# A change to a kernel

A Trainium2 kernel in raw Bass. Each change is traced through the code before it is run; then its result is given, and at the end why.

## The inputs

From the reference program:

~~~python
kernel_name = 'mk_sandwich_d2_jaxref_r8_cc9c5e'
~~~

The reference program's inputs, by name, type and shape:

~~~text
L0_attn_x: float32 [4, 1024, 128]
L0_attn_qkv_w: float32 [128, 384]
L0_attn_qkv_b: float32 [384]
L0_attn_out_w: float32 [128, 128]
L0_attn_out_b: float32 [128]
L0_attn_g_attn: float32 [128]
L0_attn_b_attn: float32 [128]
L0_attn_g1: float32 [128]
L0_attn_b1: float32 [128]
L0_attn_g2: float32 [128]
L0_attn_b2: float32 [128]
L0_attn_w_ctx: float32 [128, 128]
L0_attn_w_x: float32 [128, 128]
L0_attn_b_inl: float32 [128]
L0_attn_ff_w1: float32 [128, 512]
L0_attn_ff_b1: float32 [512]
L0_attn_ff_w2: float32 [512, 128]
L0_attn_ff_b2: float32 [128]
L0_ffn_Wg: float32 [128, 8]
L0_ffn_bg: float32 [8]
L0_ffn_W1: float32 [8, 128, 512]
L0_ffn_b1: float32 [8, 512]
L0_ffn_W2: float32 [8, 512, 128]
L0_ffn_b2: float32 [8, 128]
L1_attn_norm_w: float32 [128]
L1_attn_norm_b: float32 [128]
L1_attn_in_proj_w: float32 [128, 512]
L1_attn_conv_w: float32 [256, 4]
L1_attn_conv_b: float32 [256]
L1_attn_x_proj_w: float32 [256, 96]
L1_attn_dt_proj_w: float32 [64, 256]
L1_attn_dt_proj_b: float32 [256]
L1_attn_A_log: float32 [256, 16]
L1_attn_D_param: float32 [256]
L1_attn_out_proj_w: float32 [256, 128]
L1_ffn_g_info: float32 [12, 2, 128]
L1_ffn_W_qkv: float32 [128, 384]
L1_ffn_W_proj: float32 [128, 128]
L1_ffn_b_proj: float32 [128]
~~~

## The kernel

This version passes the check below. Parts that the changes do not touch are left out, as marked.

~~~python
from contextlib import ExitStack
import concourse.bass as bass
from concourse import mybir
F32 = mybir.dt.float32
BF16 = mybir.dt.bfloat16
I32 = mybir.dt.int32
ALU = mybir.AluOpType
ACT = mybir.ActivationFunctionType
AX = mybir.AxisListType
P = 128
B, S, D = 4, 1024, 128
CH = 512
H, HD = 16, 8
SCALE = float(HD) ** -0.5
GH = 4
GROUPS = B * H // GH
# ... lines 17 to 24 left out
QT = S // P
REG = 5
XQ = 32
FF = 512
E = 8
# ... lines 30 to 36 left out
                  ("moe_b2", E), ("norm_w", 1), ("norm_b", 1), ("conv_w", CI * KC), ("conv_b", CI), ("dt_b", CI),
                  ("A_log", CI * DS), ("D_param", CI), ("q_gate", 1), ("proj_b", 1), ("part12", 1), ("part2", 1),
                  ("mask_mul", 1), ("mask_add", 1), ("mask_reg", 1)):
    COLS[_name] = (sum(n for _, n in COLS.values()), _n)
NCOLS = sum(n for _, n in COLS.values())
def build(nc, a, out):
# ... lines 43 to 49 stand in the diff
    dens_o, dens_x = (t.rearrange("b g (j r) n -> b (g j) r n", r=32)[:, :, HD:2 * HD, :] for t in (scratch_o, scratch_x))
    with ExitStack() as ctx:
        def sb(name, shape, dt=F32):
            return ctx.enter_context(nc.sbuf_tensor(name, shape, dt))
        phase_sems = []
        def sem(name):
# ... lines 56 to 61 left out
        x_res = sb("x_res", [P, B * S])
        h0 = sb("h0", [P, B * S])
        v_tok = sb("v_tok", [P, B * QT * D])
# ... lines 65 to 67 left out
        for name, shape, dt in (
                ("cols", [P, NCOLS], F32), ("qkv_w", [P, 3 * D], F32), ("v_bias", [P, CH], F32),
                ("out_w", [P, D], F32), ("w_ctx", [P, D], F32), ("w_x", [P, D], F32),
                ("ff_w1", [P, FF], F32), ("ff_w2", [P, FF // P, D], F32), ("Wg", [P, E], F32), ("bg", [P, CH // P * E], F32),
                ("W1", [P, E, FF], F32), ("W2", [P, E, FF // P, D], F32), ("in_proj_w", [P, 2 * DI], F32),
                ("x_proj_dt", [P, CI, DR], F32), ("x_proj_bc", [P, CI, 3 * 2 * DS], F32), ("dt_proj_w", [DR, DI], F32),
                ("out_proj_w", [P, CI, D], F32), ("qkv2_w", [P, 3 * D], F32), ("proj_w", [P, D], F32),
                ("ident", [P, P], F32), ("mean_w", [P, P], F32), ("centre_w", [P, P], F32),
                ("head_sel", [P, H], F32), ("head_back", [H, P], F32), ("sim_sum", [H, P], F32), ("iota", [P, CH // P, E], F32),
# ... lines 77 to 86 left out
        bc_parts = sb("bc_parts", [6 * DS, S], BF16)
# ... lines 88 to 93 left out
        work = sb("work", [P, NWK, S])
        ps = ctx.enter_context(nc.psum_tensor("ps", [P, 8, CH], F32))
# ... lines 96 to 111 left out
        CONV = work[:, 17:20, :].rearrange("p a n -> p (a n)")[:, 0:CI * (KC - 1 + S)].rearrange("p (i n) -> p i n", i=CI)
        def norm_sems(tag):
            return {k: sem(f"{tag}_{k}") for k in ("centred", "squared", "var", "log", "rstd", "out", "affine")}
        pair = (SQ, RSTD, [bank(c, 0) for c in range(2)], [bank(c, 3) for c in range(2)])
        def norm_pe(pe, s, n, src, ready, tiles=pair):
            sq, _, centred, var = tiles
            for c in range(len(sq)):
                ready(pe, c)
                nc.tensor.matmul(centred[c], w["centre_w"][:, :], src[c], start=True, stop=True).then_inc(s["centred"], 1)
# ... lines 121 to 123 left out
        def norm_act(act, s, n, twice=False, both=None, tiles=pair):
            sq, rstd, centred, var = tiles
            for c in range(len(rstd)):
                act.wait_ge(s["centred"], n + c)
                nc.scalar.activation(sq[c], centred[c], ACT.Square).then_inc(s["squared"], 1)
            for c in range(len(rstd)):
# ... lines 130 to 136 left out
                nc.scalar.activation(rstd[c], var[c], ACT.Ln, bias=bias, scale=scale).then_inc(s["log"], 1)
                act.wait_ge(s["log"], n + c)
                nc.scalar.activation(rstd[c], rstd[c], ACT.Exp, scale=-0.5).then_inc(s["rstd"], 1)
        def norm_dve(dve, s, n, dst, gain=None, shift=None, tiles=pair):
            _, rstd, centred, _ = tiles
            for c in range(len(rstd)):
                dve.wait_ge(s["rstd"], n + c)
                nc.vector.tensor_tensor(dst[c], centred[c], rstd[c], ALU.mult).then_inc(s["out"], 1)
                if gain:
                    dve.wait_ge(s["out"], n + c)
                    nc.vector.tensor_scalar(dst[c], dst[c], col(gain), col(shift), ALU.mult,
# ... lines 148 to 151 left out
        def qkv_pe(pe, s, n, weights, src, ready):
            for c in range(2):
                ready(pe, c)
                for i in range(2):
                    mm = nc.tensor.matmul(bank(c, 1 + i), weights[:, i * D:(i + 1) * D], src[c], start=True, stop=True)
# ... lines 157 to 161 left out
        def qkv_act(act, s, n, biased, parts):
            for c in range(2):
# ... lines 164 to 169 left out
                nc.scalar.copy(parts[c][:, 0, :, :], QK32[c]).then_inc(s["part1"], 1)
            for c in range(2):
                act.wait_ge(s["rest"], n + c)
                nc.scalar.copy(parts[c][:, 1, :, :], REST[c]).then_inc(s["part2"], 1)
        def qkv_dve(dve, s, n, b, biased, parts):
            for c in range(2):
                dve.wait_ge(s["v"], n + c)
                dst = v_tok[:, bass.ds(b * S, S)].rearrange("p (g k f) -> p g k f", g=H // GH, k=QT)[:, :, 4 * c:4 * c + 4, :]
                src = bank(c, 3).rearrange("p (k g f) -> p g k f", k=4, g=H // GH)
# ... lines 179 to 200 left out
        NB = 3
# ... lines 202 to 207 left out
        EB = [[work[:, 13 + 2 * i + pr, :].rearrange("p (a n) -> p a n", a=2) for pr in range(2)] for i in range(2)]
        EX = work[:, 18, :].rearrange("p (a n) -> p a n", a=2)
        OS = chunks(17)
        SX = work[:, 20, 0:XQ]
        ZEROS = work[:, 19, :]
        SA = [ps[:, i, :] for i in range(3)]
        SB = [ps[:, 3 + 2 * pr:5 + 2 * pr, :] for pr in range(2)]
        OB = ps[:, 7, :]
# ... lines 216 to 220 left out
        def attention(tag, causal):
            NX = 0 if causal else 1
# ... lines 223 to 232 left out
            NU = 2 * NP1
# ... lines 234 to 272 left out
            loaded = [sem(f"{tag}_loaded{p}") for p in range(NB)]
            s_xrows = [sem(f"{tag}_xrows{p}") for p in range(NB)]
            m_rows = [sem(f"{tag}_m_rows{p}") for p in range(NB)]
# ... lines 276 to 282 left out
            def sp_load(sp, gi, p):
                for j in range(GH):
                    r = RT * (j % 2)
                    sp.dma_start(KP[p][r:r + HR, j // 2, :], scratch_k[gi * GH + j, :, :]).then_inc(loaded[p], 16)
                    sp.dma_start(q_cols(p, j, 0, S)[r:r + HR, :], scratch_q[gi * GH + j, :, :]).then_inc(loaded[p], 16)
# ... lines 288 to 295 left out
            def sp_store(sp, gi, o):
# ... lines 297 to 299 left out
                else:
                    q = 1 if o else 0
                    dst = scratch_o.rearrange("b g p n -> (b g) p n")[gi, :, q * CH:(q + 1) * CH]
                    sp.dma_start(dst, OS[q]).then_inc(o_stored[o], 16)
# ... lines 304 to 312 left out
            def pe_max(pe, gi, p, k, i):
                base = gi * (NU + 1)
                if i == 0:
                    pe.wait_ge(loaded[p], k * LOAD)
                if i == NP1:
                    pe.wait_ge(sems["scores1_read"], base + NU - 1)
# ... lines 319 to 322 left out
                if pr == "x":
                    pe.wait_ge(s_xrows[p], 16 * GH)
                    pe.wait_ge(sems["scores1_read"], base + 1 + 2 * i - 1)
# ... lines 326 to 337 left out
                for par in range(2):
                    u = 2 * i + par
                    pe.wait_ge(sems["scores1_read"], base + 1 + max(0, u - 2))
                    rows = slice(RT * par, RT * par + HR)
                    dst = SA[u % 3]
                    mm = nc.tensor.matmul(dst[:, 0:width], q_cols(p, 2 * pr + par, qt * P, P)[rows, :],
                                          KP[p][rows, pr, half * CH:half * CH + width], start=True, stop=not diag)
                if diag:
                    for part in range(2):
                        for par in range(2):
                            dst = SA[(2 * i + par) % 3]
# ... lines 349 to 382 left out
            def pe_values(pe, gi, p, n):
# ... lines 384 to 400 left out
                for j in range(GH):
                    src = EB[slot_at[n]][j // 2][:, j % 2, off:CH]
                    mm = nc.tensor.matmul(OB[32 * j:32 * j + 32, off:CH], VP[p][:, kc, j, :], src,
                                          start=(kc == 0), stop=(kc == lastk[qh]))
                mm.then_inc(sems["pv_done"], 1)
            def pe_step(pe, gi, p, k, ahead):
                def maxima(items):
                    for d, i in items:
                        if d <= ahead:
                            pe_max(pe, gi + d, (p + d) % NB, k + (p + d) // NB, i)
                for n in range(NQ):
# ... lines 412 to 415 left out
                    elif ahead:
                        pe_scores(pe, gi + 1, (p + 1) % NB, k + (p + 1) // NB, n + 2 - NQ)
# ... lines 418 to 435 left out
            def act_copy(act, gi, o):
                act.wait_ge(sems["pv_done"], gi * NQ + ends[o] + 1)
                act.wait_ge(o_stored[o], gi * 16 + 16)
                dst, src = (SX, OB[:, 0:XQ]) if NX and o == 1 else (OS[1 if o else 0], OB)
                nc.scalar.copy(dst, src).then_inc(sems["o_sb"], 1)
            def dve_max(dve, gi, p, i):
# ... lines 442 to 446 left out
                for par in range(2):
                    if pr == "x":
                        dst = m_cat[:, par, 32:33]
                    else:
                        at = QT * (2 * pr + par) + qt
                        dst = m_cat[:, half, at:at + 1]
                    nc.vector.tensor_reduce(dst, SA[(2 * i + par) % 3][:, 0:width], AX.X,
# ... lines 454 to 472 left out
            def dve_step(dve, gi, p, ahead):
                for n in range(NQ):
                    for d, i in plan[2 * n] + plan[2 * n + 1]:
                        if d <= ahead:
                            dve_max(dve, gi + d, (p + d) % NB, i)
            return dict(locals())
        def run_attention(tag, causal, loads=()):
# ... lines 480 to 482 left out
            v_init, s_w2 = sem(f"{tag}_v_init"), sem(f"{tag}_w")
            s_init = [sem(f"{tag}_init{p}") for p in range(NB)]
            s_xrows = t["s_xrows"]
            with nc.Block() as block:
                @block.sync
                def _(sp):
                    for q in range(NO):
                        sp.sem_inc(t["o_stored"][q], 16)
                    for g in range(NB):
# ... lines 492 to 496 left out
                                sp.dma_start(x_cols(g, j)[r:r + 2, :], a["x_rows"]).then_inc(s_xrows[g], 16)
                    t["sp_rows"](sp, 0, 0)
                    for name in loads:
                        dst = w[name][tuple(slice(None) for _ in w[name].shape)]
                        sp.dma_start(dst, a[name]).then_inc(s_w2, 16)
                    for g in range(GROUPS):
# ... lines 503 to 514 stand in the diff
                def _(pe):
                    for i in range(NP1 + 1):
                        t["pe_max"](pe, 0, 0, 1, i)
                    for i in range(LEAD):
                        t["pe_max"](pe, 1, 1, 1, i)
                    for n in range(2):
                        t["pe_scores"](pe, 0, 0, 1, n)
                    for g in range(GROUPS):
                        t["pe_step"](pe, g, g % NB, g // NB + 1, ahead[g])
                @block.scalar
                def _(act):
                    act.preload_act_table_set("natural_log_exp_and_others")
                    for g in range(GROUPS):
                        t["act_step"](act, g, g % NB, g > 0)
                    t["act_copy"](act, GROUPS - 1, NO - 1)
                @block.vector
                def _(dve):
# ... lines 532 to 537 left out
                    for g in range(GROUPS):
                        t["dve_step"](dve, g, g % NB, ahead[g])
                def pool_v(pool, gi, p):
                    rows = v_tok[:, bass.ds(gi * (QT * GH * HD), QT * GH * HD)].rearrange(
# ... lines 542 to 544 left out
                def _(pool):
                    for p in range(1, NB):
                        pool.memset(KP[p], 1.0).then_inc(s_init[p], 1)
                    for p in range(NB):
                        pool.memset(VP[p], 0.0).then_inc(v_init, 1)
                        pool.wait_ge(v_init, 2 * p + 1)
# ... lines 551 to 556 stand in the diff
                        pool.wait_ge(sems["pv_done"], (g - NB + 1) * NQ)
                        pool_v(pool, g, g % NB)
        s_w, s_halves, s_zero = sem("s_w"), sem("s_halves"), sem("s_zero")
        s_gate, s_rows0 = [sem(f"s_gate{i}") for i in range(8)], sem("s_rows0")
        zero_tile = work[:, 1, :].bitcast(BF16)[:, 0:S]
        with nc.Block() as block:
            @block.sync
            def _(sp):
                for name in early:
                    dst = w[name][tuple(slice(None) for _ in w[name].shape)]
                    sp.dma_start(dst, a[name]).then_inc(s_w, 16)
                for name, of in halves:
                    for r in (0, RT):
                        src = a[of].rearrange("(h i) n -> i h n", h=2)
                        sp.dma_start(w[name][r:r + RT, :, :], src).then_inc(s_halves, 16)
                sp.wait_ge(s_halves, 16 * 2 * len(halves))
                sp.wait_ge(s_zero, 1)
                for b in range(B):
# ... lines 575 to 577 left out
                sp.wait_ge(s_rows0, 16 * 2 * B)
# ... lines 579 to 627 left out
        with nc.Block() as block:
            @block.sync
            def _(sp):
# ... lines 631 to 633 left out
                def load(b):
                    for c in range(2):
                        sp.wait_ge(a_free, b * 2 + c + 1)
                        sp.dma_start(XIN[c], x_dram[bass.ds(b * QT + 4 * c, 4), :, :].rearrange("t p f -> p t f")
                                     ).then_inc(a_x[c], 16)
                load(0)
                with sp.Fori(0, B // 2 - 1) as i:
                    for s in range(2):
                        b = i * 2 + s
                        load(b + 1)
                        qkv_store(sp, a_qkv, b * 2 + 1, b, a_stored[s], A_PARTS[s])
                load(B - 1)
                for s in range(2):
                    qkv_store(sp, a_qkv, (B - 2 + s) * 2 + 1, B - 2 + s, a_stored[s], A_PARTS[s])
                for s in range(2):
                    for c in range(2):
                        sp.wait_ge(a_stored[s][c], STORED * (B // 2) + 16)
            @block.tensor
            def _(pe):
                pe.sem_inc(a_free, 2)
                with pe.Fori(0, B) as b:
# ... lines 655 to 663 left out
                    def normed(pe, c):
                        pe.wait_ge(a_norm["affine"], b * 2 + c + 1)
                        pe.wait_ge(a_norm["log"], b * 2 + c + 1)
# ... lines 667 to 678 left out
            def _(dve):
                dve.sem_inc(a_centred_read, 1)
                with dve.Fori(0, B // 2) as i:
                    for s in range(2):
# ... lines 683 to 687 left out
                        for c in range(2):
# ... lines 689 to 693 left out
                            dve.wait_ge(a_norm["rstd"], n + c)
# ... lines 695 to 701 left out
            def _(pool):
                with pool.Fori(0, B) as b:
                    for c in range(2):
                        pool.wait_ge(a_copied, b * 2 + c + 1)
                        nc.gpsimd.tensor_copy(x_res[:, bass.ds(b * S + c * CH, CH)], XR[c]).then_inc(a_kept, 1)
# ... lines 707 to 709 left out
        C = 4
# ... lines 711 to 728 left out
        with nc.Block() as block:
            @block.sync
            def _(sp):
                def load(t):
                    for c in range(C):
                        src = heads_o[t * 2 + c // 2, :, :, (c % 2) * CH:(c % 2 + 1) * CH]
                        sp.dma_start(G_OL[c], src).then_inc(g_ol[c], 16)
                        src = dens_o[t * 2 + c // 2, :, :, (c % 2) * CH:(c % 2 + 1) * CH]
                        sp.dma_start(G_DEN[c], src).then_inc(g_ol[c], 16)
# ... lines 738 to 864 left out
                            nc.gpsimd.tensor_tensor(G_CW[c], G_GV[c], FACTOR, ALU.mult).then_inc(cs["scaled"], 1)
                            pool.wait_ge(cs["scaled"], t * (2 * STEPS - 2) + 2 * s + c // 2 + 1)
                            nc.gpsimd.tensor_tensor(G_CW[c], G_CW[c], G_XS[c], ALU.subtract).then_inc(cs["drag"][c], 1)
        end_phase()
        TB = B * S // P
        NBK = TB + E - 1
# ... lines 871 to 882 stand in the diff
        IOTA_E, TRI, IOTA_B, IOTA_K = cols_at(10, TB * E), cols_at(10, P, 256), cols_at(10, TB, 384), cols_at(10, NBK, 416)
        CMP = cols_at(10, E * NBK, 512)
        TRI_D = cols_at(11, P)
        GMAX, GMIN, POS, POS_I, OWNER_I = (cols_at(11, 40, 128 + 40 * i) for i in range(5))
        POS_I, OWNER_I = POS_I.bitcast(I32), OWNER_I.bitcast(I32)
        N_E, NB_E, END_E, BASE_E, OWNER = (cols_at(11, n, 328 + 40 * i) for i, n in enumerate((E, E, E, E, NBK)))
        DIAG = [cols_at(11, P, 640 + P * i) for i in range(2)]
        BIAS = cols_at(12, E * (D + M)).rearrange("p (e n) -> p e n", e=E)
        WSZ = FF + D + M
        WS = [cols_at(13, WSZ, 64 + WSZ * i) for i in range(3)]
        XB = [cols_at(15, RW, RW * i) for i in range(NX_B)]
        XT = [cols_at(16, P, 64 + P * i) for i in range(2)]
        STAT = [cols_at(16, 6, 320 + 16 * i) for i in range(3)]
        MV = [cols_at(16, 4, 368 + 16 * i) for i in range(3)]
        SLOT_I = [cols_at(16, 1, 416 + 4 * i).bitcast(I32) for i in range(4)]
        HS_M = chunks(19)
        YB = [cols_at(20, P, P * i) for i in range(4)]
        YR = [cols_at(20, P, 512 + P * i) for i in range(3)]
        m_bank = [[ps[:, 2 * c + i, :] for i in range(2)] for c in range(C)]
        m_tiles = (M_SQ, M_RSTD, [m_bank[c][0] for c in range(C)], [m_bank[c][1] for c in range(C)])
        T_PS, H_PS, Y_PS = ([ps[:, k + i, :] for i in range(2)] for k in (0, 2, 4))
        PRE_PS, CNT_PS = ps[:, 6, 0:TB * E], ps[:, 7, 0:TB * E]
        BIAS_PS = ps[:, 6:8, :].rearrange("p a n -> p (a n)")
        ln = norm_sems("m_norm")
# ... lines 907 to 913 stand in the diff
        with nc.Block() as block:
            @block.sync
# ... lines 916 to 931 stand in the diff
                    src = [x_res[:, (t * C + c) * CH:(t * C + c + 1) * CH] for c in range(C)]
                    def banks_free(pe, c):
                        if t:
                            pe.wait_ge(ms["x_tok"], (t - 1) * C + c + 1)
                            pe.wait_ge(ms["logit"], (t - 1) * C + c + 1)
                    norm_pe(pe, ln, t * C + 1, src, banks_free, tiles=m_tiles)
                    for c in range(C):
                        pe.wait_ge(ln["out"], t * C + c + 1)
                        for k in range(CH // P):
                            mm = nc.tensor.matmul(m_bank[c][1][:, k * E:(k + 1) * E], M_NRM[t][c][:, k * P:(k + 1) * P],
                                                  w["Wg"][:, :], start=True, stop=True)
                        mm.then_inc(ms["gates"], 1)
                        for k in range(CH // P):
                            mm = nc.tensor.transpose(m_bank[c][0][:, k * P:(k + 1) * P], M_NRM[t][c][:, k * P:(k + 1) * P],
                                                     w["ident"][:, :])
                        mm.then_inc(ms["turned"], 1)
                pe.wait_ge(ms["x_tok"], 2 * C)
# ... lines 949 to 952 left out
                for e in range(E):
# ... lines 954 to 956 left out
                    nc.tensor.matmul(BIAS_PS[:, e * D:(e + 1) * D], ONES[:, 0:P], DIAG[e % 2], start=True,
                                     stop=True).then_inc(ms["bias_ps"], 1)
                def turn(i):
                    pe.wait_ge(xb_in[i % NX_B], 16 * (i // NX_B + 1))
                    if i >= 2:
                        pe.wait_ge(ms["xt"], i - 1)
                    nc.tensor.transpose(T_PS[i % 2][:, 0:P], XB[i % NX_B][:, 0:D], w["ident"][:, :]).then_inc(ms["block_t"], 1)
                turn(0)
                pe.wait_ge(ms["owner"], 1)
                for i in range(NBK + 1):
                    if i < NBK:
# ... lines 968 to 975 left out
                    if i + 1 < NBK:
                        turn(i + 1)
                    if i:
                        k = i - 1
                        owner = pe.value_load(OWNER_I[0:1, k:k + 1], min_val=0, max_val=E - 1)
                        pe.wait_ge(ms["relu"], M * (k + 1))
                        if k >= 2:
                            pe.wait_ge(ms["y_sb"], k - 1)
                        for m in range(M):
                            mm = nc.tensor.matmul(Y_PS[k % 2][:, 0:D], HS_M[k % 2][:, m * P:(m + 1) * P],
                                                  w["W2"][:, bass.ds(owner, 1), m, :].rearrange("p a d -> p (a d)"),
                                                  start=(m == 0), stop=(m == M - 1))
                        mm.then_inc(ms["out"], 1)
                for k in range(TB // 4):
                    pe.wait_ge(fetched[k], 64)
                    if k >= 4:
                        pe.wait_ge(ms["added"], k - 3)
                    for j in range(4):
                        mm = nc.tensor.transpose(ps[:, k % 4, j * P:(j + 1) * P], Y_TOK[:, 4 * k + j, :], w["ident"][:, :])
                    mm.then_inc(ms["back"], 1)
            @block.scalar
            def _(act):
                act.preload_act_table_set("natural_log_exp_and_others")
                for t in range(2):
# ... lines 1000 to 1007 stand in the diff
                            act.wait_ge(ms["out"], i - 1)
                        act.wait_ge(ms["hidden"], i + 1)
                        for m in range(M):
                            nc.scalar.activation(HS_M[i % 2][:, m * P:(m + 1) * P], H_PS[i % 2][:, m * P:(m + 1) * P], ACT.Relu,
                                                 bias=WS[i % 3][:, FF + D + m:FF + D + m + 1]).then_inc(ms["relu"], 1)
                    if i >= 2:
                        k = i - 2
                        mv = MV[k % 3]
                        act.wait_ge(ms["mv"], k + 1)
                        nc.scalar.activation(mv[:, 2:3], mv[:, 1:2], ACT.Ln, bias=eps_col[:, 0:1]).then_inc(ms["log"], 1)
                        act.wait_ge(ms["log"], k + 1)
                        nc.scalar.activation(mv[:, 3:4], mv[:, 2:3], ACT.Exp, scale=-0.5).then_inc(ms["rstd"], 1)
            @block.vector
            def _(dve):
                for t in range(2):
                    norm_dve(dve, ln, t * C + 1, M_NRM[t], tiles=m_tiles)
                    for c in range(C):
                        at = (t * C + c) * 32
                        dve.wait_ge(ms["gates"], t * C + c + 1)
                        nc.vector.tensor_tensor(LOGIT[:, at:at + 32], m_bank[c][1][:, 0:32], w["bg"][:, :],
# ... lines 1028 to 1035 left out
                nc.vector.tensor_reduce(GMAX[:, 0:TB], by_tile(LOGIT), AX.X, ALU.max).then_inc(ms["g_max"], 1)
                dve.wait_ge(ms["g_max"], 1)
                nc.vector.tensor_tensor(by_tile(LESS), by_tile(LOGIT), spread(GMAX[:, 0:TB], E), ALU.is_lt).then_inc(ms["g_less"], 1)
# ... lines 1039 to 1043 left out
                nc.vector.tensor_reduce(GMIN[:, 0:TB], by_tile(CAND), AX.X, ALU.min).then_inc(ms["g_min"], 1)
                dve.wait_ge(ms["g_min"], 1)
                nc.vector.tensor_tensor(HOT.rearrange("p (e j) -> p j e", e=E), by_tile(IOTA_E), spread(GMIN[:, 0:TB], E),
# ... lines 1047 to 1052 left out
                cmp = CMP[:, 0:E * TB].rearrange("p (e j) -> p e j", e=E)
                blocks = IOTA_B.rearrange("p (a j) -> p a j", a=1).broadcast_to([P, E, TB])
                nc.vector.tensor_tensor(cmp, spread(N_E, TB), blocks, ALU.is_gt).then_inc(ms["route"], 1)
# ... lines 1056 to 1064 left out
                first = by_expert(R_T)[:, :, 0:1].rearrange("p e a -> p (e a)")
                dve.wait_ge(ms["route"], 8)
                nc.vector.scalar_tensor_tensor(out=BASE_E, in0=BASE_E, scalar=float(P), in1=first, op0=ALU.mult,
                                               op1=ALU.subtract).then_inc(ms["route"], 1)
                dve.wait_ge(ms["route"], 9)
                nc.vector.tensor_tensor(by_expert(R_T), by_expert(R_PRE), spread(BASE_E, TB), ALU.add).then_inc(ms["route"], 1)
# ... lines 1071 to 1073 left out
                nc.vector.tensor_reduce(POS[:, 0:TB], R_PRE.rearrange("p (e j) -> p j e", e=E), AX.X, ALU.add).then_inc(ms["route"], 1)
                dve.wait_ge(ms["route"], 12)
                nc.vector.tensor_copy(POS_I[:, 0:TB], POS[:, 0:TB]).then_inc(ms["pos"], 1)
                cmp = CMP.rearrange("p (k e) -> p k e", e=E)
                ends = END_E.rearrange("p (a e) -> p a e", a=1).broadcast_to([P, NBK, E])
# ... lines 1079 to 1082 left out
                nc.vector.tensor_scalar(OWNER_I[:, 0:NBK], OWNER, float(E - 1), None, ALU.min).then_inc(ms["owner"], 1)
                hidden_bias = w["cols"][:, COLS["moe_b1"][0]:COLS["moe_b1"][0] + E * M]
                nc.vector.tensor_copy(BIAS[:, :, D:D + M], hidden_bias.rearrange("p (e m) -> p e m", e=E)).then_inc(ms["bias"], 1)
                for e in range(E):
                    if e >= 2:
                        dve.wait_ge(ms["bias_ps"], e - 1)
                    nc.vector.tensor_scalar(DIAG[e % 2], w["ident"][:, :], col("moe_b2", e), None, ALU.mult).then_inc(ms["diag"], 1)
                dve.wait_ge(ms["bias_ps"], E)
                nc.vector.tensor_copy(BIAS[:, :, 0:D], BIAS_PS.rearrange("p (e n) -> p e n", e=E)).then_inc(ms["bias"], 1)
                def take(i):
                    dve.wait_ge(ms["block_t"], i + 1)
# ... lines 1094 to 1099 stand in the diff
                        take(i + 1)
                    if 1 <= i <= NBK:
                        k = i - 1
                        dve.wait_ge(ms["out"], k + 1)
                        nc.vector.tensor_tensor(YR[k % 3], Y_PS[k % 2][:, 0:D], WS[k % 3][:, FF:FF + D],
                                                ALU.add).then_inc(ms["y_sb"], 1)
                        dve.wait_ge(ms["y_sb"], k + 1)
                        nc.vector.bn_stats(STAT[k % 3], YR[k % 3]).then_inc(ms["stat"], 1)
                        dve.wait_ge(ms["stat"], k + 1)
                        if k >= 3:
                            dve.wait_ge(ms["y_norm"], k - 2)
                        nc.vector.bn_aggr(MV[k % 3][:, 0:2], STAT[k % 3]).then_inc(ms["mv"], 1)
                    if i >= 2:
                        k = i - 2
                        dve.wait_ge(ms["rstd"], k + 1)
                        if k >= 4:
                            dve.wait_ge(y_out[k % 4], 16 * (k // 4))
                        nc.vector.tensor_scalar(YB[k % 4], YR[k % 3], MV[k % 3][:, 0:1], MV[k % 3][:, 3:4], ALU.subtract,
                                                ALU.mult).then_inc(ms["y_norm"], 1)
                for k in range(TB // 4):
                    dve.wait_ge(ms["back"], k + 1)
                    at = slice(k * CH, (k + 1) * CH)
                    nc.vector.tensor_tensor(x_res[:, at], ps[:, k % 4, :], x_res[:, at], ALU.add).then_inc(ms["added"], 1)
            @block.gpsimd
            def _(pool):
                pool.iota(IOTA_E, [[0, TB], [1, E]], base=0, channel_multiplier=0, allow_small_or_imprecise_dtypes=True).then_inc(ms["consts"], 1)
                pool.iota(TRI_D, [[1, P]], base=0, channel_multiplier=-1, allow_small_or_imprecise_dtypes=True).then_inc(ms["consts"], 1)
# ... lines 1127 to 1139 stand in the diff
                        pool.wait_ge(ms["y_sb"], i - 2)
                    nc.gpsimd.tensor_copy(WS[i % 3][:, 0:FF], w["W1"][:, bass.ds(e, 1), :].rearrange(
# ... lines 1142 to 1152 stand in the diff
        DA = [ps[:, 2 + h, :] for h in range(2)]
        HS = [[work[:, k, :] for k in ks] for ks in ((17, 18), (2, 4))]
        CR = [work[:, k, :] for k in (1, 3)]
        SP1 = [[work[:, 15 + c, i * CH:(i + 1) * CH] for i in range(CI)] for c in range(2)]
        SP2 = chunks(20)
        YT = DBU
# ... lines 1159 to 1173 left out
        def cols_of(b, c):
            return bass.ds(b * S + c * CH, CH)
        with nc.Block() as block:
            @block.sync
            def _(sp):
                for c in range(2):
                    sp.sem_inc(c_stored[c], 16)
                for b in range(B):
                    qkv_store(sp, qs, b * 2 + 1, b, c_stored, PARTS)
                for c in range(2):
                    sp.wait_ge(c_stored[c], STORED * B + 16)
            @block.tensor
            def _(pe):
                for b in range(B):
# ... lines 1188 to 1262 left out
            def _(act):
                for b in range(B):
# ... lines 1265 to 1283 left out
                    for c in range(2):
                        act.wait_ge(cs["xp"], n + c)
                        nc.scalar.copy(DT[c], bank(c, 1)[0:DR, :]).then_inc(cs["dt"], 1)
# ... lines 1287 to 1297 left out
                    for k in range(DS):
                        for i in range(CI):
# ... lines 1300 to 1304 left out
                            if i == 0:
# ... lines 1306 to 1308 left out
                                nc.scalar.copy(CR[k % 2], ps[:, 0:2, :].rearrange("p a n -> p (a n)")).then_inc(cs["c_sb"], 1)
# ... lines 1310 to 1320 left out
            def _(dve):
# ... lines 1322 to 1324 left out
                for b in range(B):
# ... lines 1326 to 1333 left out
                    for c in range(2):
                        for tap in range(KC):
                            for i in range(CI):
                                k = b * 16 + c * 8 + 2 * tap + i + 1
                                src = CONV[:, i, c * CH + tap:c * CH + tap + CH]
# ... lines 1339 to 1418 left out
                    for c in range(2):
                        dve.wait_ge(cs["sim"], n + c)
                        nc.vector.tensor_scalar(h0[:, cols_of(b, c)], bank(c, 2), 1.0, None, ALU.mult).then_inc(cs["sim_kept"], 1)
                        first = REG if c == 0 else 0
                        nc.vector.tensor_reduce(lim_part[c][:, 0:1], bank(c, 2)[:, first:CH], AX.X, ALU.min)
                        nc.vector.tensor_reduce(lim_part[c][:, 1:2], bank(c, 2)[:, first:CH], AX.X, ALU.max).then_inc(cs["lim_part"], 1)
# ... lines 1425 to 1447 left out
        with nc.Block() as block:
# ... lines 1449 to 1473 left out
            def _(sp):
                for b in range(0, B, 2):
                    sp.wait_ge(d_regs, b + 2)
                    for k, (dram, row) in enumerate(((scratch_q, R_MASK), (scratch_q, R_MASK + 1), (scratch_k, R_MASK),
                                                     (scratch_k, R_MASK + 1))):
                        dst = dram[b * H:(b + 2) * H, row, :].rearrange("(b h) n -> h b n", b=2)
                        src = mask_rows[32 * k:32 * k + H, b * S:(b + 2) * S].rearrange("h (b n) -> h b n", b=2)
                        sp.dma_start(dst, src).then_inc(d_stored, 16)
                sp.wait_ge(d_stored, 16 * 4 * (B // 2))
# ... lines 1483 to 1485 left out
        fs = {k: sem("f_" + k) for k in ("x_log", "x_inv", "x_norm", "den_log", "den_inv", "ol", "reg_sum", "reg", "proj", "ao", "xr", "turned", "y_sb", "ox")}
# ... lines 1487 to 1499 left out
        with nc.Block() as block:
            @block.sync
            def _(sp):
# ... lines 1503 to 1505 left out
                for t in range(TRIPS):
                    for c in range(NC):
                        src = heads_o[2 * t + c // 2, :, :, (c % 2) * CH:(c % 2 + 1) * CH]
                        sp.dma_start(F_OL[t][c], src).then_inc(f_ol[t], 16)
                        src = dens_o[2 * t + c // 2, :, :, (c % 2) * CH:(c % 2 + 1) * CH]
                        sp.dma_start(F_DEN[t][c], src).then_inc(f_ol[t], 16)
                for t in range(TRIPS):
                    for c in range(NC):
                        sp.wait_ge(fs["y_sb"], t * NC + c + 1)
# ... lines 1515 to 1519 left out
            def _(pe):
                for t in range(TRIPS):
                    n = t * NC + 1
                    pe.wait_ge(fs["reg"], 2 * t + 2)
                    for c in range(NC):
                        pe.wait_ge(fs["ol"], n + c)
                        if t:
                            pe.wait_ge(fs["y_sb"], n - NC + c)
# ... lines 1528 to 1536 left out
            def _(act):
                act.preload_act_table_set("natural_log_exp_and_others")
                act.wait_ge(fs["ox"], 32 * B)
# ... lines 1540 to 1542 left out
                for t in range(TRIPS):
# ... lines 1544 to 1550 left out
                    for c in range(NC):
# ... lines 1552 to 1554 left out
                        nc.scalar.copy(F_YO[c], acc[c]).then_inc(fs["y_sb"], 1)
# ... lines 1556 to 1640 left out
~~~

## The check

Each version is built for the chip and then run in the instruction-level simulator with its race detector on. The run must end, and the outputs must be finite and agree with the reference within bounds. A version can fail by a data race, a semaphore race, a deadlock, NaN or inf, wrong values, a read of memory that it has not written, or a refusal by the build. The simulator fills memory that was never written with NaN and refuses most reads of bytes that still belong to an earlier tile.

## Change 1, to the kernel above

~~~diff
--- before.py
+++ after.py
@@ -43,7 +43,9 @@
     scratch_q = nc.dram_tensor("scratch_q", [B * H, HR, S], BF16).ap()
     scratch_k = nc.dram_tensor("scratch_k", [B * H, HR, S], BF16).ap()
     ROWS = B * S + (E - 1) * P
-    scratch_xs, scratch_ys = (nc.dram_tensor(name, [ROWS, D], F32).ap() for name in ("scratch_xs", "scratch_ys"))
+    ROW = D + 4
+    scratch_xs = nc.dram_tensor("scratch_xs", [ROWS, ROW], F32).ap()
+    scratch_yt = nc.dram_tensor("scratch_yt", [B * S + ROWS, D], F32).ap()
     scratch_o = nc.dram_tensor("scratch_o", [B, H // GH, P, S], F32).ap()
     scratch_x = nc.dram_tensor("scratch_x", [B, H // GH, P, XQ], F32).ap()
     heads_o, heads_x = (t.rearrange("b g (j r) n -> b (g j) r n", r=32)[:, :, 0:HD, :] for t in (scratch_o, scratch_x))
@@ -503,12 +505,16 @@
                         t["sp_step"](sp, g, g % NB, g + 1 < GROUPS, g + NB < GROUPS)
                     if loads:
                         sp.wait_ge(s_w2, 16 * len(loads))
-                        sp.wait_ge(v_init, 2 * NB + 1)
-                        for at in range(0, ROWS, 8 * P):
-                            n = min(8, (ROWS - at) // P)
-                            dst = scratch_xs[at:at + n * P, :].rearrange("(p r) d -> p (r d)", p=P)
-                            sp.dma_start(dst, ZEROS[:, 0:n * D]).then_inc(s_w2, 16)
-                        sp.wait_ge(s_w2, 16 * (len(loads) + (ROWS + 8 * P - 1) // (8 * P)))
+                        sp.wait_ge(v_init, 2 * NB + 2)
+                        for at in range(0, ROWS, 7 * P):
+                            n = min(7, (ROWS - at) // P)
+                            dst = scratch_xs[at:at + n * P, 0:D].rearrange("(r p) d -> p r d", p=P)
+                            src = ZEROS[:, 0:n * D].rearrange("p (r n) -> p r n", r=n)
+                            sp.dma_start(dst, src).then_inc(s_w2, 16)
+                        dst = scratch_xs[:, D:D + 1].rearrange("(r p) d -> p r d", p=P)
+                        src = ZEROS[:, 7 * D:7 * D + ROWS // P].rearrange("p (r a) -> p r a", a=1)
+                        sp.dma_start(dst, src).then_inc(s_w2, 16)
+                        sp.wait_ge(s_w2, 16 * (len(loads) + (ROWS + 7 * P - 1) // (7 * P) + 1))
                     for q in range(NO):
                         sp.wait_ge(t["o_stored"][q], 16 * (GROUPS + 1))
                 @block.tensor
@@ -551,6 +557,9 @@
                         pool.memset(VP[p][:, :, :, HD:2 * HD], 1.0).then_inc(v_init, 1)
                         pool.wait_ge(v_init, 2 * p + 2)
                     pool.memset(ZEROS, 0.0).then_inc(v_init, 1)
+                    pool.wait_ge(v_init, 2 * NB + 1)
+                    pool.iota(ZEROS[:, 7 * D:7 * D + ROWS // P], [[P, ROWS // P]], base=B * S, channel_multiplier=1,
+                              allow_small_or_imprecise_dtypes=True).then_inc(v_init, 1)
                     for g in range(NB):
                         pool_v(pool, g, g)
                     for g in range(NB, GROUPS):
@@ -871,12 +880,12 @@
         C = 4
         M = FF // P
         NX_B = 8
-        RW = D
+        RW = D + 4
         def cols_at(slot, n, at=0):
             return flat[:, slot * S + at:slot * S + at + n]
         M_SQ, M_RSTD = (chunks(2 * i) + chunks(2 * i + 1) for i in range(2))
         M_NRM = [chunks(4 + 2 * t) + chunks(5 + 2 * t) for t in range(2)]
-        X_TOK = v_tok[:, :].rearrange("p (j d) -> p j d", j=TB)
+        X_TOK = [v_tok[:, j * RW:(j + 1) * RW] for j in range(TB - 1)] + [cols_at(18, RW)]
         Y_TOK = h0[:, :].rearrange("p (j d) -> p j d", j=TB)
         LOGIT, LESS, CAND, R_PRE = (cols_at(8, TB * E, i * TB * E) for i in range(4))
         HOT, R_INC, R_T, ONES = (cols_at(9, TB * E, i * TB * E) for i in range(4))
@@ -907,7 +916,7 @@
         ms = {k: sem("m_" + k) for k in (
             "consts", "tri", "gates", "turned", "x_tok", "logit", "g_max", "g_less", "g_cand", "g_min", "hot", "counts", "count",
             "route", "pos", "owner", "scattered", "diag", "bias_ps", "bias", "staged", "block_t", "xt", "hidden", "relu",
-            "out", "y_sb", "stat", "mv", "log", "rstd", "y_norm", "back", "added")}
+            "out", "y_sb", "stat", "mv", "log", "rstd", "y_norm", "back", "added", "slots", "number")}
         xb_in = [sem(f"m_xb{i}") for i in range(NX_B)]
         y_out = [sem(f"m_y_out{i}") for i in range(4)]
         fetched = [sem(f"m_fetched{i}") for i in range(TB // 4)]
@@ -916,16 +925,16 @@
             def _(sp):
                 def load(i):
                     if i >= NX_B:
-                        sp.wait_ge(ms["block_t"], i - NX_B + 1)
+                        sp.wait_ge(ms["slots"], i - NX_B + 1)
                     sp.dma_start(XB[i % NX_B], scratch_xs[i * P:(i + 1) * P, :]).then_inc(xb_in[i % NX_B], 16)
                 sp.wait_ge(ms["scattered"], 16 * TB)
-                for i in range(6):
+                for i in range(NBK):
                     load(i)
-                for i in range(NBK):
-                    if i + 6 < NBK:
-                        load(i + 6)
-                    sp.wait_ge(ms["y_norm"], i + 1)
-                    sp.dma_start(scratch_ys[i * P:(i + 1) * P, :], YB[i % 4]).then_inc(y_out[i % 4], 16)
+                for k in range(4):
+                    sp.wait_ge(y_out[k], 16 * ((NBK - k + 3) // 4))
+                for k in range(TB // 4):
+                    src = scratch_yt[k * CH:(k + 1) * CH, :].rearrange("(j p) d -> p j d", p=P)
+                    sp.dma_start(Y_TOK[:, 4 * k:4 * k + 4, :], src).then_inc(fetched[k], 16)
             @block.tensor
             def _(pe):
                 for t in range(2):
@@ -1000,8 +1009,14 @@
                     norm_act(act, ln, t * C + 1, tiles=m_tiles)
                     for c in range(C):
                         act.wait_ge(ms["turned"], t * C + c + 1)
-                        dst = v_tok[:, (t * C + c) * CH:(t * C + c + 1) * CH]
-                        nc.scalar.copy(dst, m_bank[c][0]).then_inc(ms["x_tok"], 1)
+                        first = (t * C + c) * 4
+                        if first + 4 < TB:
+                            dst = v_tok[:, first * RW:(first + 4) * RW].rearrange("p (j n) -> p j n", j=4)[:, :, 0:D]
+                            nc.scalar.copy(dst, m_bank[c][0].rearrange("p (j n) -> p j n", j=4)).then_inc(ms["x_tok"], 1)
+                        else:
+                            dst = v_tok[:, first * RW:(first + 3) * RW].rearrange("p (j n) -> p j n", j=3)[:, :, 0:D]
+                            nc.scalar.copy(dst, m_bank[c][0][:, 0:3 * D].rearrange("p (j n) -> p j n", j=3))
+                            nc.scalar.copy(X_TOK[TB - 1][:, 0:D], m_bank[c][0][:, 3 * D:4 * D]).then_inc(ms["x_tok"], 1)
                 for i in range(NBK + 2):
                     if i < NBK:
                         if i >= 2:
@@ -1094,6 +1109,9 @@
                     if i >= 2:
                         dve.wait_ge(ms["hidden"], i - 1)
                     nc.vector.tensor_copy(XT[i % 2], T_PS[i % 2][:, 0:P]).then_inc(ms["xt"], 1)
+                    if i >= 4:
+                        dve.wait_ge(y_out[i % 4], 16 * (i // 4))
+                    nc.vector.tensor_copy(SLOT_I[i % 4], XB[i % NX_B][:, D:D + 1]).then_inc(ms["slots"], 1)
                 take(0)
                 for i in range(NBK + 2):
                     if i + 1 < NBK:
@@ -1127,13 +1145,24 @@
                 pool.iota(IOTA_B, [[P, TB]], base=0, channel_multiplier=0, allow_small_or_imprecise_dtypes=True).then_inc(ms["consts"], 1)
                 pool.iota(IOTA_K, [[1, NBK]], base=0, channel_multiplier=0, allow_small_or_imprecise_dtypes=True).then_inc(ms["consts"], 1)
                 pool.memset(ONES, 1.0).then_inc(ms["consts"], 1)
+                number = v_tok[:, 0:(TB - 1) * RW].rearrange("p (j n) -> p j n", n=RW)[:, :, D:D + 4]
+                pool.iota(number, [[P, TB - 1], [0, 4]], base=0, channel_multiplier=1,
+                          allow_small_or_imprecise_dtypes=True).then_inc(ms["number"], 1)
+                pool.iota(X_TOK[TB - 1][:, D:D + 4], [[0, 4]], base=(TB - 1) * P, channel_multiplier=1,
+                          allow_small_or_imprecise_dtypes=True).then_inc(ms["number"], 1)
+                pool.wait_ge(ms["number"], 2)
                 pool.wait_ge(ms["x_tok"], 2 * C)
                 pool.wait_ge(ms["pos"], 1)
                 for j in range(TB):
                     pool.indirect_dma_start(out=scratch_xs[:, :], out_offset=bass.IndirectOffsetOnAxis(ap=POS_I[:, j:j + 1], axis=0),
-                                            in_=X_TOK[:, j, :], in_offset=None).then_inc(ms["scattered"], 16)
+                                            in_=X_TOK[j], in_offset=None).then_inc(ms["scattered"], 16)
                 pool.wait_ge(ms["owner"], 1)
                 pool.wait_ge(ms["bias"], 2)
+                def place(k):
+                    pool.wait_ge(ms["y_norm"], k + 1)
+                    pool.wait_ge(ms["slots"], k + 1)
+                    pool.indirect_dma_start(out=scratch_yt[:, :], out_offset=bass.IndirectOffsetOnAxis(ap=SLOT_I[k % 4], axis=0),
+                                            in_=YB[k % 4], in_offset=None).then_inc(y_out[k % 4], 16)
                 for i in range(NBK):
                     e = pool.value_load(OWNER_I[0:1, i:i + 1], min_val=0, max_val=E - 1)
                     if i >= 3:
@@ -1142,11 +1171,10 @@
                         "p a n -> p (a n)")).then_inc(ms["staged"], 1)
                     nc.gpsimd.tensor_copy(WS[i % 3][:, FF:WSZ], BIAS[:, bass.ds(e, 1), :].rearrange(
                         "p a n -> p (a n)")).then_inc(ms["staged"], 1)
-                for k in range(4):
-                    pool.wait_ge(y_out[k], 16 * ((NBK - k + 3) // 4))
-                for j in range(TB):
-                    pool.indirect_dma_start(out=Y_TOK[:, j, :], out_offset=None, in_=scratch_ys[:, :],
-                                            in_offset=bass.IndirectOffsetOnAxis(ap=POS_I[:, j:j + 1], axis=0)).then_inc(fetched[j // 4], 16)
+                    if i >= 4:
+                        place(i - 4)
+                for k in range(NBK - 4, NBK):
+                    place(k)
         end_phase()
         CV = [[work[:, 13 + c, i * CH:(i + 1) * CH] for i in range(CI)] for c in range(2)]
         SZ, U, DL, DU, DBU, HC = ([work[:, k + i, :] for i in range(CI)] for k in (5, 7, 9, 11, 15, 19))
~~~

### Trace

1. Hunks in order.
- DRAM: `scratch_xs` becomes [4992, 132] and `scratch_ys` becomes `scratch_yt` [9088, 128].
- Attention SP block: the zero fill goes in sevens, one DMA is added for column D, and the `v_init` wait becomes 8.
- Attention Pool block: an iota into ZEROS[:, 896:935].
- MoE layout: `RW` is 132 and `X_TOK` is a list (31 pieces of v_tok, one at slot 18).
- Two semaphores are added, `slots` and `number`.
- MoE SP: loads wait on `slots`, stores are gone, and `fetched` DMAs are added.
- ACT: strided copies into v_tok.
- DVE: a `SLOT_I` copy in `take`.
- Pool: number iotas, `place(k)` scatters; the gathers are removed.

2. Layout in fp32 columns. v_tok has 4*8*128 = 4096 columns, and 31*132 = 4092 fits. XB is 8*132 = 1056 from slot 15, so it reaches column 32 of slot 16; XT starts at 64 there. SLOT_I ends at 429, past MV's end at 404. BIAS is 1056 from slot 12 and reaches column 32 of slot 13, where WS starts at 64; WS ends at 64+3*644 = 1996, within slots 13 and 14. No printed MoE name uses slot 18. No overlap appears.

3. Attention fill. `v_init` on Pool: 6 from the VP memsets, 7 from ZEROS, then `pool.wait_ge(v_init, 2 * NB + 1)` orders the iota behind the memset, and the iota makes 8. SP waits for 8. Loop: at = 0, 896, ..., 4480, which is 6 DMAs, the last with n = min(7, 512//128) = 4. (4992+895)//896 = 6, plus 1 for the number DMA, matches the wait. The number of row r*128+p is 4096+r*128+p, at most 9087, inside 9088 rows. The lines inside `pool_v` are partly left out, but it runs after the iota.

4. Are all 132 columns of every row of `scratch_xs` written? The fill covers 0:D and D:D+1. Scattered rows carry all 132. Padding rows therefore keep columns 129 to 131 unwritten, and `sp.dma_start(XB[i % NX_B], scratch_xs[i * P:(i + 1) * P, :])` copies them. Consumers read only XB[:, 0:D] for the transpose and XB[:, D:D+1] for the slot, so no arithmetic touches the NaN. Whether a mere DMA copy is reported is not something the printed text decides. This stays a possible fault.

5. X_TOK writes. For t=1, c=3, first = 28 and 28+4 < 32 is false, so three tiles go to v_tok columns 3696 to 4092 and the fourth to slot 18. Other groups, for example first=24, write columns 3168 to 3696. The increment sits on the last copy; ScalarE is a strict FIFO. The iotas write only columns D:D+4 of each piece, disjoint from the ACT copies, and `pool.wait_ge(ms["number"], 2)` precedes the scatters. Numbers j*128+p are token indices, exact in fp32.

6. The XB ring. PE waits xb_in before the transpose, DVE waits block_t before `take` reads column D, and load(i) waits slots ≥ i-7, which is the DVE copy of block i-8. load(8) waits 1; load(38) waits 31. Each xb_in semaphore has one DMA in flight. Ordered.

7. Could `take` deadlock with `place`? DVE at loop i runs take(i+1), which waits for place(i-3). That place sits in Pool trip i+1, behind `pool.wait_ge(ms["y_sb"], (i + 1) - 2)`, i.e. i-1. DVE reached y_sb = i-1 in loop i-1. It also needs y_norm ≥ i-2, whose last increment is k=i-3, again in loop i-1, and slots ≥ i-2, already met. With i=3: take(4) needs place(0), Pool trip 4, y_sb ≥ 2, y_norm ≥ 1, all from loop 2. With i=37: take(38) waits y_out[2] ≥ 16*9, given by k = 2, 6, ..., 34. Pool trip 38 waits y_sb ≥ 36, from DVE loop 36. There is no cycle.

8. SLOT_I and YB reuse. take(i) waits for place(i-4) before rewriting SLOT_I[i%4]; y_norm k waits for place(k-4) before YB[k%4]. Each y_out semaphore thus has one scatter in flight. Indices are unique: tokens 0..4095 once each, and padding at 4096 and up. SP's final waits are 16*10, 16*10, 16*10 and 16*9, that is 39 scatters in all. They complete.

9. The fetch. Formerly Pool issued 32 gathers, `.then_inc(fetched[j // 4], 16)`, four per semaphore, total 64. Now SP issues, for each k in 0..7, one DMA covering four tiles: `sp.dma_start(Y_TOK[:, 4 * k:4 * k + 4, :], src).then_inc(fetched[k], 16)`. The total on each `fetched[k]` is 16. Who waits? PE: `pe.wait_ge(fetched[k], 64)`. Does any hunk alter it? The SP hunk shifts lines by 9 (916 to 925), and the next hunk is at 1000 to 1009, still a shift of 9; no hunk lies between, and the PE wait stands in that stretch. So it still asks for 64.

10. Another source for the missing 48? The Pool gathers are deleted, and the semaphores are created as `fetched = [sem(f"m_fetched{i}") ...]` for this phase alone. The MoE SP block and the shown Pool tail hold no further increment. The Trainium skill's page on DMA says a DMA adds 16 in total across its engines, however many tiles it covers, so one DMA with increment 16 cannot yield 64.

11. Consequence at k=0: fetched[0] stops at 16 and PE blocks for ever. `back` stays 0, DVE blocks at `dve.wait_ge(ms["back"], k + 1)`, and the block never ends. This happens on every schedule.

12. Weighing. The unserved `fetched` wait is certain. The unwritten padding columns 129 to 131 would be met earlier, at the XB load, but only if copying such bytes counts as a failure, and no compute operand includes them. The slot recycling, the ring of eight and the number fill all hold. The forecast is a hang on PE's first `fetched` wait.

Verdict before the run: it deadlocks (chance of passing: 3 in 100).

### Result

The version was refused by the build.

~~~text
ValueError: Your last dimension for scratch_xs ap.ap=[[132, 128], [16896, 39]] isn't contiguous! This results in O(n) DMAs for 1 element each. Fix or silence with `dma_start(..., allow_slow_non_contiguous=True)` or `with nc.allow_non_contiguous_dma(reason=...)`, which add [1, 1] padding
  line 1666, in kernel: build(nc, handles, out)
  line 717, in build: run_attention("b", True, [name for name in w if name not in early and not name.endswith("_h")])
  line 489, in run_attention: @block.sync
  line 516, in _: sp.dma_start(dst, src).then_inc(s_w2, 16)
~~~

## Trying a fix

The message refuses an access pattern of `scratch_xs` with [step, count] pairs [132, 128] and [16896, 39]: 128 partitions one row of 132 apart, 39 blocks of 128 * 132 = 16896 elements, and no unit-step run. That is the added `dst = scratch_xs[:, D:D + 1]...`, whose last dimension has one element, so each run is one number. Steps 4 and 10 met the same DMA, yet no step foresaw this refusal. A repair that silences nothing needs a run of several adjacent elements. Filling all four tail columns D:D + 4 supplies it, and it also writes the padding columns that step 4 left open. The source then needs 39 * 4 = 156 columns, but ZEROS has only 1024 - 896 = 128 after seven tiles, so the fill must go in sixes: 768 + 156 = 924. Separately, step 9's wait stands: each `fetched[k]` receives 16, while PE asks for 64.

~~~diff
--- before.py
+++ after.py
@@ -507,13 +507,13 @@
                         sp.wait_ge(s_w2, 16 * len(loads))
                         sp.wait_ge(v_init, 2 * NB + 2)
-                        for at in range(0, ROWS, 7 * P):
-                            n = min(7, (ROWS - at) // P)
+                        for at in range(0, ROWS, 6 * P):
+                            n = min(6, (ROWS - at) // P)
                             dst = scratch_xs[at:at + n * P, 0:D].rearrange("(r p) d -> p r d", p=P)
                             src = ZEROS[:, 0:n * D].rearrange("p (r n) -> p r n", r=n)
                             sp.dma_start(dst, src).then_inc(s_w2, 16)
-                        dst = scratch_xs[:, D:D + 1].rearrange("(r p) d -> p r d", p=P)
-                        src = ZEROS[:, 7 * D:7 * D + ROWS // P].rearrange("p (r a) -> p r a", a=1)
+                        dst = scratch_xs[:, D:D + 4].rearrange("(r p) d -> p r d", p=P)
+                        src = ZEROS[:, 6 * D:6 * D + 4 * (ROWS // P)].rearrange("p (r a) -> p r a", a=4)
                         sp.dma_start(dst, src).then_inc(s_w2, 16)
-                        sp.wait_ge(s_w2, 16 * (len(loads) + (ROWS + 7 * P - 1) // (7 * P) + 1))
+                        sp.wait_ge(s_w2, 16 * (len(loads) + (ROWS + 6 * P - 1) // (6 * P) + 1))
                     for q in range(NO):
                         sp.wait_ge(t["o_stored"][q], 16 * (GROUPS + 1))
@@ -559,5 +559,5 @@
                     pool.memset(ZEROS, 0.0).then_inc(v_init, 1)
                     pool.wait_ge(v_init, 2 * NB + 1)
-                    pool.iota(ZEROS[:, 7 * D:7 * D + ROWS // P], [[P, ROWS // P]], base=B * S, channel_multiplier=1,
+                    pool.iota(ZEROS[:, 6 * D:6 * D + 4 * (ROWS // P)], [[P, ROWS // P], [0, 4]], base=B * S, channel_multiplier=1,
                               allow_small_or_imprecise_dtypes=True).then_inc(v_init, 1)
                     for g in range(NB):
@@ -997,5 +997,5 @@
                         mm.then_inc(ms["out"], 1)
                 for k in range(TB // 4):
-                    pe.wait_ge(fetched[k], 64)
+                    pe.wait_ge(fetched[k], 16)
                     if k >= 4:
                         pe.wait_ge(ms["added"], k - 3)
~~~

The number DMA now ends in a run of four elements, so the refusal goes. The fill takes seven DMAs, the last of three tiles since 4992 - 4608 = 384, and the final wait counts seven plus one. ZEROS is read up to column 924 of 1024. PE's wait matches one DMA per semaphore. What remains is a fault in left-out lines, such as another user of slot 18, or a second build refusal; both look less likely than a pass. Chance of passing: 83 in 100.

The patched version passed the check.

The run confirms the five edits together, on the simulator and not on a chip. The patch cures the refusal: the number DMA moves four adjacent elements, and nothing is silenced. It gives up one tile per fill DMA, so seven replace six. Neither the hang nor the padding columns was tested alone. "Steps 4 and 10 met the same DMA" is false: steps 3 and 4 did, while step 10 is about `fetched`.

## Why change 1 failed

In raw Bass, the build refuses a DMA whose pattern has a last dimension that is not contiguous, unless the code explicitly allows it, and the Trainium skill's page on DMA (Bandwidth & Descriptors) gives the cost of such a pattern: one descriptor per element. Before the change a row was only D wide, and the fill wrote whole rows as `p (r d)`. The second fault's rule is that a wait may ask only for what its increments add up to; four gathers formerly supplied it.

On a chip. The build refuses this version, so no program exists and nothing reaches a chip.

The trace in hindsight. Step 3 missed the fault, though its counts are right. It counted the number DMA into the wait, with "plus 1 for the number DMA, matches the wait", and checked the row numbers, but never wrote out the destination's access pattern. One column out of rows of `ROW = D + 4` elements has no two adjacent elements, and that is visible from the slice and the tensor's shape alone.

Steps 9 to 11 found a real mismatch between PE's wait and the DMA that serves it, and the patched version changes that wait. The hang was not run, because the build stops at an earlier line, so step 12 ranked it first wrongly. Step 12 was also false in saying that the number fill holds: that is the DMA which the build refused.

Step 4 was right that columns 129 to 131 of padding rows stay unwritten. Whether the simulator objects to copying them was not run. The patched version writes them through `D:D + 4`.

To carry over. When a change adds a DMA on a slice of a wider DRAM row, a single column included, write out its step and count pairs and check that the last dimension is contiguous, before counting semaphores.
